# A change to a kernel

A Trainium2 kernel in raw Bass. Each change is traced through the code before it is run; then its result is given, and at the end why.

## The inputs

From the reference program:

~~~python
kernel_name = 'mk_prb_d1_jaxref_r4_515a58'
~~~

The reference program's inputs, by name, type and shape:

~~~text
L0_attn_hidden_states: float32 [1, 2048, 512]
L0_attn_w_qkv: float32 [1536, 512]
L0_attn_w_o: float32 [512, 512]
L0_ffn_gate_W_packed: int32 [4096, 256]
L0_ffn_gate_scales: float32 [4096, 16]
L0_ffn_up_W_packed: int32 [4096, 256]
L0_ffn_up_scales: float32 [4096, 16]
L0_ffn_down_W_packed: int32 [512, 2048]
L0_ffn_down_scales: float32 [512, 128]
~~~

## The kernel

This version passes the check below. Parts that the changes do not touch are left out, as marked.

~~~python
import numpy as np
import concourse.bass as bass
from concourse import mybir
from contextlib import ExitStack
F32 = mybir.dt.float32
F32R = mybir.dt.float32r
BF16 = mybir.dt.bfloat16
F16 = mybir.dt.float16
I32 = mybir.dt.int32
ALU = mybir.AluOpType
ACT = mybir.ActivationFunctionType
AX = mybir.AxisListType
P = 128
S = 2048
H = 512
NH = 16
D = H // NH
MLP = 4096
KT = H // P
TT = S // P
W = 512
TC = S // W
EPS = 1e-5
MASKED = -float(2 ** 100)
NO_MAX = -3.0e38
# ... lines 26 to 30 left out
def norm_and_project(nc, x, wqkv_t, qk_scratch, v_scratch, xn_lo_scratch, xn_hi, xn_lo):
    LOADS = 4
    PER = TT // LOADS
    UNITS_QK = 2 * KT * TC
    UNITS = UNITS_QK + TT
    SLOTS = 4
    with ExitStack() as ctx:
        def sb(name, shape, dt):
            return ctx.enter_context(nc.sbuf_tensor(name, shape, dt))
        def sem(name):
            return ctx.enter_context(nc.semaphore(name))
# ... lines 42 to 45 left out
        ident = sb("ident1", [P, P], F32)
# ... lines 47 to 72 left out
        stored = [sem(f"stored{i}") for i in range(SLOTS)]
# ... lines 74 to 76 left out
        def _(sp):
# ... lines 78 to 87 left out
            for u in range(UNITS):
                sp.wait_ge(hi_made, u + 1)
                if u < UNITS_QK:
                    sp.wait_ge(lo_made, u + 1)
                    ot, tc = divmod(u, TC)
                    rows = slice((ot % KT) * P, (ot % KT + 1) * P)
# ... lines 94 to 107 left out
        def _(pool):
            nc.gpsimd.memset(ident[:, :], 0.0).then_inc(ident_made, 1)
            pool.wait_ge(ident_made, 1)
            nc.gpsimd.affine_select(out=ident[:, :], in_=ident[:, :], compare_op=ALU.not_equal, fill=1.0,
                                    base=0, pattern=[[-1, P]], channel_multiplier=1).then_inc(ident_made, 1)
        @block.scalar
        def _(act):
            def root(i):
                act.wait_ge(stats_made, (2 * PER + 1) * (i + 1))
                cols = slice(i * PER, (i + 1) * PER)
# ... lines 118 to 131 left out
            for u in range(UNITS):
# ... lines 133 to 138 left out
                else:
# ... lines 140 to 142 left out
                    nc.scalar.activation(out_v[:, tt % 2, :], pj[:, u % SLOTS, :], ACT.Copy).then_inc(hi_made, 1)
        @block.vector
        def _(dve):
            def norm(i):
                n = (2 * PER + 1) * i
                cols = slice(i * PER, (i + 1) * PER)
# ... lines 149 to 151 left out
                for k, tt in enumerate(range(i * PER, (i + 1) * PER)):
# ... lines 153 to 155 left out
                nc.vector.tensor_scalar(var_eps[:, cols], mean_var[:, cols, 1], EPS, None,
                                        ALU.add).then_inc(stats_made, 1)
                dve.wait_ge(std_made, i + 1)
                nc.vector.reciprocal(rstd[:, cols], std[:, cols]).then_inc(rstd_made, 1)
                dve.wait_ge(rstd_made, i + 1)
                for tt in range(i * PER, (i + 1) * PER):
                    nc.vector.tensor_scalar(x_sb[:, tt, :], x_sb[:, tt, :], mean_var[:, tt, 0:1],
                                            rstd[:, tt:tt + 1], ALU.subtract, ALU.mult).then_inc(xn_made, 1)
            norm(0)
            for i in range(LOADS):
                if i + 1 < LOADS:
                    norm(i + 1)
                if i > 0:
                    dve.wait_ge(w_hi_made, i)
                    cols = slice((i - 1) * H, i * H)
                    nc.vector.tensor_tensor(w_lo[:, :, cols], w_sb[:, :, cols], w_hi[:, :, cols].bitcast(F32),
                                            ALU.subtract).then_inc(w_lo_made, 1)
                for tt in range(i * PER, (i + 1) * PER):
                    dve.wait_ge(xn_hi_made, tt + 1)
                    cols = slice(tt * P, (tt + 1) * P)
                    nc.vector.tensor_tensor(xn_lo[:, :, cols],
                                            pt[:, tt % 2, :].rearrange("p (k t) -> p k t", k=KT),
                                            xn_hi[:, :, cols].bitcast(F32), ALU.subtract).then_inc(xn_lo_made, 1)
            for u in range(UNITS_QK):
                dve.wait_ge(hi_made, u + 1)
                nc.vector.tensor_tensor(out_lo[:, u % SLOTS, :], pj[:, u % SLOTS, :],
                                        out_hi[:, u % SLOTS, :].bitcast(F32), ALU.subtract).then_inc(lo_made, 1)
        @block.tensor
        def _(pe):
            pe.wait_ge(ident_made, 2)
            for tt in range(TT):
# ... lines 187 to 189 left out
                for kt in range(KT):
                    par, half = divmod(kt, 2)
                    first = 2 * P * half + par
                    last = nc.tensor.transpose(pt[:, tt % 2, kt * P:(kt + 1) * P],
                                               x_sb[:, tt, first:first + 2 * P - 1:2], ident[:, :])
                last.then_inc(transposed, 1)
            pe.wait_ge(xn_lo_made, TT)
            for u in range(UNITS):
                if u % (KT * TC) == 0:
                    pe.wait_ge(w_lo_made, u // (KT * TC) + 1)
                if u >= SLOTS:
                    if u - SLOTS < UNITS_QK:
                        pe.wait_ge(lo_made, u - SLOTS + 1)
                    else:
                        pe.wait_ge(hi_made, u - SLOTS + 1)
                for kt in range(KT):
                    if u < UNITS_QK:
                        ot, tc = divmod(u, TC)
                        o, t = slice(ot * P, (ot + 1) * P), slice(tc * W, (tc + 1) * W)
                        last = mm3(nc, pj[:, u % SLOTS, :], w_hi[:, kt, o], w_lo[:, kt, o],
                                   xn_hi[:, kt, t], xn_lo[:, kt, t], kt == 0, kt == KT - 1)
                    else:
                        tt = u - UNITS_QK
                        o, t = slice(2 * H, 3 * H), slice(tt * P, (tt + 1) * P)
                        last = mm3(nc, pj[:, u % SLOTS, :], xn_hi[:, kt, t], xn_lo[:, kt, t],
# ... lines 215 to 619 stand in the diff
    CHUNKS = MLP // CN
    PAIR = 2
    ROUND = PAIR * TC
    NB = 8
    REP = P // NB
    GELU_A = 0.044715
    GELU_B = 0.7978845608028654
    CODE_SCALE = float(2 ** 14)
    with ExitStack() as ctx:
        acc = acc[:, :].rearrange("p (k t) -> p k t", k=KT)
        def sb(name, shape, dt):
            return ctx.enter_context(nc.sbuf_tensor(name, shape, dt))
        def sem(name):
            return ctx.enter_context(nc.semaphore(name))
        packed = [sb("packed", [P, 3, W], I32)[:, :, :], wo_sb[:, 0:3, :].bitcast(I32)]
# ... lines 635 to 637 left out
        pair = sb("pair", [P, W], I32)
# ... lines 639 to 659 left out
        loaded = [sem(f"ffn_loaded{i}") for i in range(2)]
# ... lines 661 to 677 left out
        def load_chunk(sp, c, par):
            cols = bass.ds(c * CN, CN)
            for m, pk in enumerate((gate_p, up_p)):
                sp.dma_start(packed[par][:, m, :].rearrange("p (k n) -> p k n", k=2),
                             pk[:, cols].rearrange("(k p) n -> p k n", p=P)).then_inc(loaded[par], 16)
            sp.dma_start(packed[par][:, 2, :], down_p[bass.ds(c * P, P), :]).then_inc(loaded[par], 16)
            for b in range(NB):
                rows = slice(b * REP, (b + 1) * REP)
                sp.dma_start(scales[par][rows, :, :].rearrange("p m (k n) -> p m k n", k=2),
                             gate_up_s[:, :, b, cols].partition_broadcast(REP)).then_inc(loaded[par], 16)
                sp.dma_start(down_scales[par][rows, :], down_s[bass.ds(c * NB + b, 1), :].rearrange("a h -> (a h)")
                             .partition_broadcast(REP)).then_inc(loaded[par], 16)
        LOADED = 16 * (3 + 2 * NB)
        @block.sync
        def _(sp):
            load_chunk(sp, 0, 0)
            for tc in range(TC):
                for half in range(2):
                    if tc >= 2:
                        sp.wait_ge(wo_added, 2 * (tc - 2) + half + 1)
                    rows = slice(half * 2 * P, (half + 1) * 2 * P)
# ... lines 699 to 718 left out
        def steps(eng, body):
# ... lines 720 to 727 left out
        def _(act):
            def hi_weights(c, par, m, first=False):
# ... lines 730 to 732 left out
                nc.scalar.activation(w_hi[par][:, m, :, :], weight[:, :, :], ACT.Copy,
                                     scale=CODE_SCALE).then_inc(weight_hi, 1)
# ... lines 735 to 745 left out
            def body(i, j, final, no_weights):
                if not no_weights:
                    c, par, _ = next_chunk(i, j)
# ... lines 749 to 758 left out
        def _(pool):
# ... lines 760 to 772 left out
        def _(dve):
# ... lines 774 to 892 left out
def layer(nc, x, x_t, wqkv_t, wo_t, gate_p, up_p, gate_up_s, down_p, down_s, out_t):
    qk_scratch = nc.dram_tensor("qk_scratch", (2, 2, H, S), F32).ap()
    v_scratch = nc.dram_tensor("v_scratch", (S, NH, D), F32).ap()
    sum_scratch = nc.dram_tensor("sum_scratch", (NH, S), F32).ap()
    rsum_scratch = nc.dram_tensor("rsum_scratch", (NH, S), F32).ap()
    xn_lo_scratch = nc.dram_tensor("xn_lo_scratch", (P, KT, S), F32).ap()
    with nc.sbuf_tensor("xn_hi", [P, KT, S], F32R) as xn_hi:
        with nc.sbuf_tensor("xn_lo_made", [P, KT, S], F32R) as xn_lo:
            norm_and_project(nc, x, wqkv_t, qk_scratch, v_scratch, xn_lo_scratch, xn_hi, xn_lo)
        with (nc.sbuf_tensor("acc", [P, KT * S], F32) as acc,
# ... lines 903 to 907 left out
def kernel(**inputs):
# ... lines 909 to 930 left out
    for name, v in laid.items():
        v = _np.ascontiguousarray(v)
        arrays[f"in_{name}"] = v
        args.append(nc.dram_tensor(f"in_{name}", v.shape, _mybir.dt.from_np(v.dtype), kind="ExternalInput").ap())
    args.append(nc.dram_tensor("out_t", (H, S), _mybir.dt.float32, kind="ExternalOutput").ap())
# ... lines 936 to 938 left out
~~~

## The check

Each version is built for the chip and then run in the instruction-level simulator with its race detector on. The run must end, and the outputs must be finite and agree with the reference within bounds. A version can fail by a data race, a semaphore race, a deadlock, NaN or inf, wrong values, a read of memory that it has not written, or a refusal by the build. The simulator fills memory that was never written with NaN and refuses most reads of bytes that still belong to an earlier tile. The race detector takes semaphore waits and drains, with what follows from them, as order. Queue order serves between TensorE's matmuls and transposes, except in the row-tile case below; on another engine it does not order a compute instruction's write after an earlier compute instruction's read, whatever the distance. It also counts as data races, when nothing orders them, two engines on one PSUM bank and 32-partition quadrant, reads included; two matmuls from different row tiles of one tiling mode into one bank and quadrant; and two Pool instructions in which different Q7 cores both read or both write the same 16 partitions, the cores being counted from each operand's start partition. A wait on an engine's compute instruction covers its earlier compute instructions. Most reads of SBUF or PSUM bytes last written under another tensor's name are refused, padding included.

## Change 1, to the kernel above

~~~diff
--- before.py
+++ after.py
@@ -215,405 +215,412 @@
                                    w_hi[:, kt, o], w_lo[:, kt, o], kt == 0, kt == KT - 1)
                 last.then_inc(projected, 1)
 def attention(nc, qk_scratch, v_scratch, sum_scratch, rsum_scratch, wo_t, wo_sb, attn_t):
-    GROUP = 4
+    PAIRS = NH // 2
+    PB = 2
     ROWS = 3 * D
-    VW = D + 1
-    CAP = W
-    QK_BUFS = GROUP
-    V_BUFS = 2
+    VW = 2 * D
+    ONE = D + 1
     E_BUFS = 4
     LEAD = 2
-    UNITS = [(i, k, min(CAP, P * (i + 1) - k)) for i in range(TT) for k in range(0, P * (i + 1), CAP)]
+    STEPS = [(qc, kt, max(0, kt * P - qc * W)) for qc in range(TC) for kt in range(4 * qc + 4)]
+    NS = len(STEPS)
+    NSTEP = PAIRS * NS
+    ND = NSTEP // 2
+    CHUNK_END = {s: STEPS[s][0] for s in range(NS) if s + 1 == NS or STEPS[s + 1][0] != STEPS[s][0]}
+    CHUNK_START = [next(s for s in range(NS) if STEPS[s][0] == qc) for qc in range(TC)]
+    DIAG = [kt >= 4 * qc for qc, kt, _ in STEPS]
+    UNITS = [(a, i, b, min(W, P * (i + 1) - b * W))
+             for r in range(TC) for i in range(4 * r, 4 * r + 4) for b in range(r + 1) for a in range(2)]
     NU = len(UNITS)
-    STEPS = [(qc, pair, 0 if pair < 2 * qc + 1 else W // 2) for qc in range(TC) for pair in range(2 * qc + 2)]
-    NS = len(STEPS)
-    ND = NS // 2
-    LAST = [s for s in range(NS) if s + 1 == NS or STEPS[s + 1][0] != STEPS[s][0]]
-    CHAIN = 3 * NS // 4
-    BESIDE = {s: [] for s in range(NS)}
-    for u in range(NU):
-        ahead_, s_ = divmod(CHAIN + u * NS // NU, NS)
-        BESIDE[s_].append((2 - ahead_, u))
-    NORMALISE = {(j, s): [] for j in range(GROUP) for s in range(NS)}
-    for n in range(2 * TC):
-        NORMALISE[GROUP - 2, CHAIN + 1 + n // 2].append((n // TC, n % TC, False))
-    for n in range(2 * TC):
-        NORMALISE[GROUP - 1, n + 8].append((2 + n // TC, n % TC, False))
-    for qc in range(TC - 1):
-        NORMALISE[GROUP - 1, LAST[qc] + 5].append((NH // GROUP - 1, qc, True))
+    UNITS_TO = [sum(1 for a, i, b, w in UNITS if i < 4 * r + 4) for r in range(TC)]
+    NUNIT = PAIRS * NU
+    MASKED_UNITS = [n for n in range(NUNIT) if UNITS[n % NU][2] == UNITS[n % NU][1] // 4]
+    FIRST = UNITS_TO[1]
+    DOUBLES_AHEAD = 12
+    unit_end, done = [], FIRST
+    for d in range(ND):
+        done = min(NUNIT, max(done + 4, min(done + 6, 4 * (d + 1) + 4 * DOUBLES_AHEAD)))
+        unit_end.append(done)
+    def units_of(d):
+        return list(range(unit_end[d - 1] if d else FIRST, unit_end[d]))
+    def doubles_with_batch(p, r):
+        last = p * NU + UNITS_TO[r]
+        return -1 if last <= FIRST else next(d for d in range(ND) if unit_end[d] >= last)
+    BATCHES = {d: [] for d in range(-1, ND)}
+    TURNS = {d: [] for d in range(-1, ND)}
+    for p in range(PAIRS):
+        for r in range(TC):
+            BATCHES[doubles_with_batch(p, r)].append((p, r))
+            for a in range(2):
+                first = p * NS + CHUNK_START[r] - LEAD
+                due = first // 2 - 1
+                if r < 2:
+                    due = p * NS // 2 - 4 + r
+                TURNS[max(-1, due)].append((p, r, a))
+    turn_index = {}
+    for d in range(-1, ND):
+        for t in TURNS[d]:
+            turn_index[t] = len(turn_index)
     with ExitStack() as ctx:
         def sb(name, shape, dt):
             return ctx.enter_context(nc.sbuf_tensor(name, shape, dt))
         def sem(name):
             return ctx.enter_context(nc.semaphore(name))
-        q_stack = [sb(f"q_stack{i}", [P, S], F32R) for i in range(QK_BUFS)]
-        k_stack = [sb(f"k_stack{i}", [P, S], F32R) for i in range(QK_BUFS)]
-        v_stack = [sb(f"v_stack{i}", [P, TT, VW], F32) for i in range(V_BUFS)]
+        q_stack = [[sb(f"q_stack{i}{a}", [P, S], F32R) for a in range(2)] for i in range(PB)]
+        k_stack = [[sb(f"k_stack{i}{a}", [P, S], F32R) for a in range(2)] for i in range(PB)]
+        v_stack = [sb(f"v_stack{i}", [P, TT, 2, VW], F32) for i in range(PB)]
         e_sb = sb("e_sb", [P, E_BUFS, 2, W], F32)
-        half_sum = sb("half_sum", [VW, 2, W], F32)
-        denom = sb("denom", [1, 2, W], F32)
+        o_sb = sb("o_sb", [P, 2, W], F32)
         recip = sb("recip", [P, W], F32)
-        COMPACT = 3 * D
-        compact, rcompact = recip[0:COMPACT, 0:W // 2], recip[0:COMPACT, W // 2:]
-        max_part = sb("max_part", [P, TT, TC], F32)
-        row_max = sb("row_max", [P, TT], F32)
-        rest1 = sb("rest1", [P, TT], F32)
-        rest2 = sb("rest2", [P, TT], F32)
-        max_cols = sb("max_cols", [P, TT, P], BF16)
+        rsum_rows = sb("rsum_rows", [P, S], F32)
+        compact = sb("compact", [P, 2 * S // P], F32)
+        rcompact = sb("rcompact", [P, 2 * S // P], F32)
+        max_part = sb("max_part", [P, 2, TT, TC], F32)
+        row_max = sb("row_max", [P, 2, TT], F32)
+        rest1 = sb("rest1", [P, 2, TT], F32)
+        rest2 = sb("rest2", [P, 2, TT], F32)
+        max_cols = sb("max_cols", [P, 2, TT, D], BF16)
         ident = sb("ident_bf", [P, P], BF16)
-        mask_q = sb("mask_q", [P, P], BF16)
-        mask_k = sb("mask_k", [P, 2 * P], BF16)
+        mask_k = sb("mask_k", [P, P], BF16)
+        score_mask = sb("score_mask", [P, W], F32)
+        masked_scores = sb("masked_scores", [P, 2, W], F32)
         p_st = ctx.enter_context(nc.psum_tensor("p_st", [P, 2, 2, W], F32))
         p_s = ctx.enter_context(nc.psum_tensor("p_s", [P, 2, W], F32))
         p_o = ctx.enter_context(nc.psum_tensor("p_o", [P, 2, W], F32))
         consts = sem("consts")
-        minus_one = sem("minus_one")
-        qk_loaded = [sem(f"qk_loaded{i}") for i in range(QK_BUFS)]
-        v_loaded = [sem(f"v_loaded{i}") for i in range(V_BUFS)]
+        filled = sem("filled")
+        o_cleared = sem("o_cleared")
+        qk_loaded = [[sem(f"qk_loaded{i}{a}") for a in range(2)] for i in range(PB)]
+        v_loaded = [sem(f"v_loaded{i}") for i in range(PB)]
         scored = sem("scored")
         maxed = sem("maxed")
-        max_step = sem("max_step")
+        row_maxed = sem("row_maxed")
+        split_step = sem("split_step")
         max_split = sem("max_split")
         max_turned = sem("max_turned")
         max_rows = sem("max_rows")
         st_ready = sem("st_ready")
         exp_done = sem("exp_done")
         pv_done = sem("pv_done")
-        half_copied = sem("half_copied")
-        denom_made = sem("denom_made")
-        o_free = sem("o_free")
-        rows_loaded = [sem(f"rows_loaded{g}") for g in range(NH // GROUP)]
-        last_rows = [sem(f"last_rows{qc}") for qc in range(TC)]
+        o_copied = sem("o_copied")
+        o_stored = [sem(f"o_stored{i}") for i in range(2)]
         sums_loaded = sem("sums_loaded")
         sums_inverted = sem("sums_inverted")
         rsums_out = sem("rsums_out")
+        rows_loaded = sem("rows_loaded")
+        normalised = sem("normalised")
         inverted = sem("inverted")
-        normalised = sem("normalised")
+        divided = sem("divided")
         wo_loaded = sem("wo_loaded")
-        sums_out = [sem(f"sums_out{i}") for i in range(2)]
         block = ctx.enter_context(nc.Block())
-        NC = 6
-        def load_qk(sp, h, par):
-            rows = bass.ds(h * D, D)
-            for strip, part in enumerate((0, 0, 1)):
-                sp.dma_start(q_stack[par][strip * D:(strip + 1) * D, :].bitcast(F32),
-                             qk_scratch[0, part, rows, :]).then_inc(qk_loaded[par], 16)
-            for strip, part in enumerate((0, 1, 0)):
-                sp.dma_start(k_stack[par][strip * D:(strip + 1) * D, :].bitcast(F32),
-                             qk_scratch[1, part, rows, :]).then_inc(qk_loaded[par], 16)
-        sum_rows = [t[:, :].bitcast(F32) for t in (q_stack[0], k_stack[0], q_stack[1], k_stack[1])]
-        def load_row(sp, scratch, h, loaded, cols=slice(0, S)):
-            sp.dma_start(sum_rows[h // GROUP][h % GROUP * D:(h % GROUP + 1) * D, cols],
-                         scratch[h, cols].partition_broadcast(D)).then_inc(loaded, 16)
-        def load_v(sp, h, par):
-            sp.dma_start(v_stack[par][:, :, 0:D],
-                         v_scratch[:, bass.ds(h, 1), :].rearrange("(t p) a d -> p t (a d)", p=P)
-                         ).then_inc(v_loaded[par], 16)
+        NC = 4
+        NF = 2 * 2 * PB + PB
+        def attn_rows(p, a, qc):
+            cols = slice((p // 2) * S + qc * W, (p // 2) * S + (qc + 1) * W)
+            return attn_t[(2 * (p % 2) + a) * D:(2 * (p % 2) + a + 1) * D, cols]
+        def turn_bank(r):
+            return 1 if r == 3 else 0
+        def load_pair(sp, p):
+            for a in range(2):
+                rows = slice((2 * p + a) * D, (2 * p + a + 1) * D)
+                for strip, (q_part, k_part) in enumerate(((0, 0), (0, 1), (1, 0))):
+                    to = slice(strip * D, (strip + 1) * D)
+                    sp.dma_start(q_stack[p % PB][a][to, :].bitcast(F32),
+                                 qk_scratch[0, q_part, rows, :]).then_inc(qk_loaded[p % PB][a], 16)
+                    sp.dma_start(k_stack[p % PB][a][to, :].bitcast(F32),
+                                 qk_scratch[1, k_part, rows, :]).then_inc(qk_loaded[p % PB][a], 16)
+        def load_v(sp, p):
+            for a in range(2):
+                sp.dma_start(v_stack[p % PB][:, :, a, 0:D],
+                             v_scratch[:, 2 * p + a, :].rearrange("(t p) d -> p t d", p=P)
+                             ).then_inc(v_loaded[p % PB], 16)
         @block.sync
         def _(sp):
-            load_qk(sp, 0, 0)
-            load_v(sp, 0, 0)
-            for h in range(1, QK_BUFS - 1):
-                load_qk(sp, h, h)
+            load_pair(sp, 0)
+            load_v(sp, 0)
+            load_pair(sp, 1)
+            load_v(sp, 1)
             sp.dma_start(wo_sb[:, :, :], wo_t.rearrange("(k p) o -> p k o", p=P)).then_inc(wo_loaded, 16)
-            def invert_sums(h, heads):
-                n = 1 if h else 0
-                for sums in sums_out:
-                    sp.wait_ge(sums, 16 * (TC // 2 * (h + heads) + 1))
-                sp.dma_start(compact[:, 0:heads * S // COMPACT],
-                             sum_scratch[h:h + heads, :].rearrange("h (a b) -> (h a) b", b=heads * S // COMPACT)
+            def store_chunk(p, qc):
+                c = p * TC + qc
+                sp.wait_ge(o_copied, c + 1)
+                for a in range(2):
+                    rows = 2 * a * D
+                    sp.dma_start(attn_rows(p, a, qc), o_sb[rows:rows + D, c % 2, :]).then_inc(o_stored[c % 2], 16)
+                    sp.dma_start(sum_scratch[2 * p + a:2 * p + a + 1, qc * W:(qc + 1) * W],
+                                 o_sb[rows + D:rows + ONE, c % 2, :]).then_inc(o_stored[c % 2], 16)
+            def load_sums(p):
+                for stored in o_stored:
+                    sp.wait_ge(stored, 64 * (p + 1) * (TC // 2))
+                if p:
+                    sp.wait_ge(sums_inverted, p)
+                sp.dma_start(compact[:, :], sum_scratch[2 * p:2 * p + 2, :].rearrange("h (a b) -> (h a) b", b=2 * S // P)
                              ).then_inc(sums_loaded, 16)
-                sp.wait_ge(sums_inverted, n + 1)
-                sp.dma_start(rsum_scratch[h:h + heads, :].rearrange("h (a b) -> (h a) b", b=heads * S // COMPACT),
-                             rcompact[:, 0:heads * S // COMPACT]).then_inc(rsums_out, 16)
-                sp.wait_ge(rsums_out, 16 * (n + 1))
-            def rows_for_normalisation(j):
-                if j == 1:
-                    invert_sums(0, 3 * GROUP)
-                    for h in range(2 * GROUP):
-                        load_row(sp, rsum_scratch, h, rows_loaded[h // GROUP])
-                elif j == 2:
-                    for h in range(2 * GROUP, 3 * GROUP):
-                        load_row(sp, rsum_scratch, h, rows_loaded[2])
-                else:
-                    invert_sums(3 * GROUP, GROUP - 1)
-                    for h in range(3 * GROUP, NH - 1):
-                        load_row(sp, rsum_scratch, h, rows_loaded[3])
-            def group(g, last):
-                for j in range(GROUP):
-                    h = g * GROUP + j
-                    sp.wait_ge(pv_done, h * NS + E_BUFS)
-                    if not (last and j + QK_BUFS - 1 >= GROUP):
-                        load_qk(sp, h + QK_BUFS - 1, (j + QK_BUFS - 1) % QK_BUFS)
-                    if not (last and j + 1 >= GROUP):
-                        load_v(sp, h + 1, (j + 1) % V_BUFS)
-                    for qc in range(TC):
-                        sp.wait_ge(denom_made, h * TC + qc + 3)
-                        sp.dma_start(sum_scratch[bass.ds(h, 1), qc * W:(qc + 1) * W],
-                                     denom[:, qc % 2, :]).then_inc(sums_out[qc % 2], 16)
-                        if last and qc == 0 and j > 0:
-                            rows_for_normalisation(j)
-                        if last and j == GROUP - 1:
-                            sp.wait_ge(sums_out[qc % 2], 16 * (h * (TC // 2) + qc // 2 + 2))
-                            load_row(sp, sum_scratch, h, last_rows[qc], slice(qc * W, (qc + 1) * W))
-            sp.sem_inc(sums_out[0], 16)
-            sp.sem_inc(sums_out[1], 16)
-            with sp.Fori(0, NH // GROUP - 1) as g:
-                group(g, False)
-            group(NH // GROUP - 1, True)
+            def load_reciprocals(p):
+                sp.wait_ge(sums_inverted, p + 1)
+                sp.dma_start(rsum_scratch[2 * p:2 * p + 2, :].rearrange("h (a b) -> (h a) b", b=2 * S // P),
+                             rcompact[:, :]).then_inc(rsums_out, 16)
+                sp.wait_ge(rsums_out, 16 * (p + 1))
+                if p >= 2:
+                    sp.wait_ge(normalised, TC * (p - 1))
+                for a in range(2):
+                    rows = (2 * (p % 2) + a) * D
+                    sp.dma_start(rsum_rows[rows:rows + D, :],
+                                 rsum_scratch[2 * p + a, :].partition_broadcast(D)).then_inc(rows_loaded, 16)
+            for p in range(PAIRS):
+                if 0 < p < PAIRS - 1:
+                    sp.wait_ge(st_ready, p * NS)
+                    load_pair(sp, p + 1)
+                    sp.wait_ge(pv_done, p * NS)
+                    load_v(sp, p + 1)
+                if p > 0:
+                    store_chunk(p - 1, TC - 1)
+                    load_sums(p - 1)
+                    load_reciprocals(p - 1)
+                if p < PAIRS - 1:
+                    for qc in range(TC - 1):
+                        store_chunk(p, qc)
             sp.wait_ge(wo_loaded, 16)
-        def ahead(g, j, s, steps, last):
-            dj, s = divmod(s + steps, NS)
-            if last and j + dj >= GROUP:
-                return None
-            return g * GROUP + j + dj, (j + dj) % GROUP, s
         @block.gpsimd
         def _(pool):
             nc.gpsimd.memset(ident[:, :], 0.0).then_inc(consts, 1)
-            nc.gpsimd.memset(mask_q[:, :], 0.0).then_inc(consts, 1)
-            nc.gpsimd.memset(mask_k[:, 0:P], MASKED).then_inc(consts, 1)
-            nc.gpsimd.memset(mask_k[:, P:], 0.0).then_inc(consts, 1)
-            nc.gpsimd.memset(max_cols[:, :, :], 0.0).then_inc(consts, 1)
-            nc.gpsimd.memset(max_part[:, :, :], NO_MAX).then_inc(consts, 1)
+            nc.gpsimd.memset(score_mask[:, :], 0.0).then_inc(consts, 1)
+            nc.gpsimd.memset(mask_k[:, :], 0.0).then_inc(consts, 1)
+            nc.gpsimd.memset(max_cols[:, :, :, :], 0.0).then_inc(consts, 1)
             pool.wait_ge(consts, NC)
             nc.gpsimd.affine_select(out=ident[:, :], in_=ident[:, :], compare_op=ALU.not_equal, fill=1.0,
                                     base=0, pattern=[[-1, P]], channel_multiplier=1).then_inc(consts, 1)
-            nc.gpsimd.affine_select(out=mask_q[:, :], in_=mask_q[:, :], compare_op=ALU.is_ge, fill=MASKED,
-                                    base=0, pattern=[[-1, P]], channel_multiplier=1).then_inc(consts, 1)
-            nc.gpsimd.affine_select(out=mask_k[:, P:], in_=mask_k[:, P:], compare_op=ALU.is_ge, fill=MASKED,
+            nc.gpsimd.affine_select(out=score_mask[:, W - P:], in_=score_mask[:, W - P:], compare_op=ALU.is_ge,
+                                    fill=MASKED, base=0, pattern=[[-1, P]], channel_multiplier=1).then_inc(consts, 1)
+            nc.gpsimd.affine_select(out=mask_k[:, :], in_=mask_k[:, :], compare_op=ALU.is_ge, fill=MASKED,
                                     base=0, pattern=[[1, P]], channel_multiplier=-1).then_inc(consts, 1)
             pool.wait_ge(consts, NC + 3)
-            for n, k in enumerate(k_stack):
-                nc.gpsimd.memset(k[ROWS:P, :].bitcast(F32), 0.0).then_inc(minus_one, 1)
-                pool.wait_ge(minus_one, 2 * n + 1)
-                nc.gpsimd.memset(k[ROWS:ROWS + 3, :].bitcast(F32), -1.0).then_inc(minus_one, 1)
-                pool.wait_ge(minus_one, 2 * n + 2)
-            for v in v_stack:
-                nc.gpsimd.memset(v[:, :, D:VW], 1.0).then_inc(minus_one, 1)
+            n = 0
+            for i in range(PB):
+                for k in k_stack[i]:
+                    nc.gpsimd.memset(k[ROWS:P, :].bitcast(F32), 0.0).then_inc(filled, 1)
+                    pool.wait_ge(filled, n + 1)
+                    nc.gpsimd.memset(k[ROWS:ROWS + 3, :].bitcast(F32), -1.0).then_inc(filled, 1)
+                    pool.wait_ge(filled, n + 2)
+                    n += 2
+                nc.gpsimd.memset(v_stack[i][:, :, :, D:VW], 1.0).then_inc(filled, 1)
+                n += 1
+                pool.wait_ge(filled, n)
+            def split(p, r, before):
+                n = p * TC + r
+                tiles = slice(4 * r, 4 * r + 4)
+                pool.wait_ge(row_maxed, n + 1)
+                if before:
+                    pool.wait_ge(normalised, before)
+                if p:
+                    pool.wait_ge(max_turned, turn_index[p - 1, r, 1] + 1)
+                nc.gpsimd.tensor_copy(max_cols[:, :, tiles, 0], row_max[:, :, tiles]).then_inc(split_step, 1)
+                pool.wait_ge(split_step, 4 * n + 1)
+                nc.gpsimd.tensor_tensor(rest1[:, :, tiles], row_max[:, :, tiles], max_cols[:, :, tiles, 0],
+                                        ALU.subtract).then_inc(split_step, 1)
+                pool.wait_ge(split_step, 4 * n + 2)
+                nc.gpsimd.tensor_copy(max_cols[:, :, tiles, 1], rest1[:, :, tiles]).then_inc(split_step, 1)
+                pool.wait_ge(split_step, 4 * n + 3)
+                nc.gpsimd.tensor_tensor(rest2[:, :, tiles], rest1[:, :, tiles], max_cols[:, :, tiles, 1],
+                                        ALU.subtract).then_inc(split_step, 1)
+                pool.wait_ge(split_step, 4 * n + 4)
+                nc.gpsimd.tensor_copy(max_cols[:, :, tiles, 2], rest2[:, :, tiles]).then_inc(max_split, 1)
+            def normalise(p, qc, before):
+                rows = slice(2 * (p % 2) * D, (2 * (p % 2) + 2) * D)
+                here = attn_t[rows, (p // 2) * S + qc * W:(p // 2) * S + (qc + 1) * W]
+                pool.wait_ge(rows_loaded, 32 * (p + 1))
+                pool.wait_ge(max_split, before)
+                if p * TC + qc:
+                    pool.wait_ge(normalised, p * TC + qc)
+                nc.gpsimd.tensor_tensor(here, here, rsum_rows[rows, qc * W:(qc + 1) * W],
+                                        ALU.mult).then_inc(normalised, 1)
+            splits = products = 0
+            for d in range(-1, ND):
+                for p, r in BATCHES[d]:
+                    split(p, r, products)
+                    splits += 1
+                p, s = divmod(2 * d, NS)
+                if p > 0 and s in (14, 16, 26, 28):
+                    normalise(p - 1, products % TC, splits)
+                    products += 1
         @block.scalar
         def _(act):
-            def max_row(h, par, r):
-                act.wait_ge(max_turned, h * TC + r + 1)
-                nc.scalar.activation(q_stack[par][ROWS:P, r * W:(r + 1) * W], p_o[ROWS:P, 0, :],
+            def max_row(p, r, a):
+                act.wait_ge(max_turned, turn_index[p, r, a] + 1)
+                nc.scalar.activation(q_stack[p % PB][a][ROWS:P, r * W:(r + 1) * W], p_o[ROWS:P, turn_bank(r), :],
                                      ACT.Copy).then_inc(max_rows, 1)
-            def exps(h, s):
-                qc, pair, q0 = STEPS[s]
-                w = W - q0
-                act.wait_ge(st_ready, h * NS + s + 1)
-                act.wait_ge(pv_done, h * NS + s + 1)
-                nc.scalar.activation(e_sb[:, s % E_BUFS, :, 0:w], p_st[:, s % 2, :, 0:w], ACT.Exp,
+            def exps(g):
+                w = W - STEPS[g % NS][2]
+                act.wait_ge(st_ready, g + 1)
+                if g >= E_BUFS:
+                    act.wait_ge(pv_done, g - E_BUFS + 1)
+                nc.scalar.activation(e_sb[:, g % E_BUFS, :, 0:w], p_st[:, g % 2, :, 0:w], ACT.Exp,
                                      scale=SCALE).then_inc(exp_done, 1)
-            def copy_half(h, s):
-                qc = STEPS[s][0]
-                act.wait_ge(pv_done, h * NS + s + 1 + E_BUFS)
-                nc.scalar.activation(half_sum[:, qc % 2, :], p_o[0:VW, qc % 2, :],
-                                     ACT.Copy).then_inc(half_copied, 1)
-            act.sem_inc(exp_done, 2)
-            for r in range(TC):
-                max_row(0, 0, r)
-            for s in range(LEAD):
-                exps(0, s)
-            def group(g, last):
-                for j in range(GROUP):
-                    h = g * GROUP + j
-                    final = last and j == GROUP - 1
-                    for d in range(ND):
-                        for s in (2 * d, 2 * d + 1):
-                            if (at := ahead(g, j, s, LEAD, last)) is not None:
-                                exps(at[0], at[2])
-                        if d >= ND - 2 and not final:
-                            for r in (2 * (d - ND + 2), 2 * (d - ND + 2) + 1):
-                                max_row(h + 1, (j + 1) % QK_BUFS, r)
-                        if 2 * d + 1 in LAST:
-                            copy_half(h, 2 * d + 1)
-            with act.Fori(0, NH // GROUP - 1) as g:
-                group(g, False)
-            group(NH // GROUP - 1, True)
+            def copy_out(p, qc):
+                c = p * TC + qc
+                act.wait_ge(pv_done, p * NS + CHUNK_START[qc] + 4 * (qc + 1))
+                if c >= 2:
+                    act.wait_ge(o_stored[c % 2], 64 * (c // 2))
+                nc.scalar.activation(o_sb[0:VW + ONE, c % 2, :], p_o[0:VW + ONE, qc % 2, :],
+                                     ACT.Copy).then_inc(o_copied, 1)
+            for t in TURNS[-1]:
+                max_row(*t)
+            for g in range(LEAD):
+                exps(g)
+            for d in range(ND):
+                p, s = divmod(2 * d - 1, NS)
+                if d and s in CHUNK_END:
+                    if p < PAIRS - 1:
+                        copy_out(p, CHUNK_END[s])
+                for g in (2 * d + LEAD, 2 * d + LEAD + 1):
+                    if g < NSTEP:
+                        exps(g)
+                for t in TURNS[d]:
+                    max_row(*t)
         @block.vector
         def _(dve):
-            dve.wait_ge(consts, NC)
-            dve.sem_inc(o_free, 2)
-            dve.sem_inc(denom_made, 2)
-            def unit_max(h, u):
-                i, k, w = UNITS[u]
-                dve.wait_ge(scored, h * NU + u + 1)
-                nc.vector.reduce_max(max_part[:, i, k // CAP:k // CAP + 1],
-                                     p_s[:, u % 2, 0:w], AX.X).then_inc(maxed, 1)
-            def split_max(h, first=False):
-                dve.wait_ge(maxed, (h + 1) * NU + 2)
-                if not first:
-                    dve.wait_ge(max_turned, h * TC)
-                nc.vector.reduce_max(row_max[:, :], max_part[:, :, :], AX.X).then_inc(max_step, 1)
-                dve.wait_ge(max_step, h * 5 + 1)
-                nc.vector.tensor_copy(max_cols[:, :, ROWS], row_max[:, :]).then_inc(max_step, 1)
-                dve.wait_ge(max_step, h * 5 + 2)
-                nc.vector.tensor_tensor(rest1[:, :], row_max[:, :], max_cols[:, :, ROWS],
-                                        ALU.subtract).then_inc(max_step, 1)
-                dve.wait_ge(max_step, h * 5 + 3)
-                nc.vector.tensor_copy(max_cols[:, :, ROWS + 1], rest1[:, :]).then_inc(max_step, 1)
-                dve.wait_ge(max_step, h * 5 + 4)
-                nc.vector.tensor_tensor(rest2[:, :], rest1[:, :], max_cols[:, :, ROWS + 1],
-                                        ALU.subtract).then_inc(max_step, 1)
-                dve.wait_ge(max_step, h * 5 + 5)
-                nc.vector.tensor_copy(max_cols[:, :, ROWS + 2], rest2[:, :]).then_inc(max_split, 1)
-            def add_halves(g, h, j, qc):
-                dve.wait_ge(half_copied, h * TC + qc + 1)
-                nc.vector.tensor_tensor(attn_t[j * D:(j + 1) * D, bass.ds(g * S + qc * W, W)],
-                                        p_o[2 * D:3 * D, qc % 2, :], half_sum[0:D, qc % 2, :],
-                                        ALU.add).then_inc(o_free, 1)
-                dve.wait_ge(sums_out[qc % 2], (h * 2 + qc // 2 + 1) * 16)
-                nc.vector.tensor_tensor(denom[:, qc % 2, :], p_o[3 * D:3 * D + 1, qc % 2, :],
-                                        half_sum[D:VW, qc % 2, :], ALU.add).then_inc(denom_made, 1)
-            for u in range(NU):
-                unit_max(0, u)
-            split_max(0, first=True)
-            for s in range(CHAIN, NS):
-                for heads, u in BESIDE[s]:
-                    unit_max(heads - 1, u)
-            def invert_compact(n, heads):
-                dve.wait_ge(sums_loaded, 16 * (n + 1))
-                if n:
-                    dve.wait_ge(rsums_out, 16 * n)
-                cols = slice(0, heads * S // COMPACT)
-                nc.vector.reciprocal(rcompact[:, cols], compact[:, cols]).then_inc(sums_inverted, 1)
-            def normalise(g, qc, last_head):
-                cols = slice(qc * W, (qc + 1) * W)
-                heads = slice(0, P) if g < NH // GROUP - 1 else slice(P - D, P) if last_head else slice(0, P - D)
-                factor = sum_rows[g][heads, cols]
-                if last_head:
-                    dve.wait_ge(last_rows[qc], 16)
-                    if qc:
-                        dve.wait_ge(normalised, qc)
-                    nc.vector.reciprocal(recip[heads, :], factor).then_inc(inverted, 1)
-                    factor = recip[heads, :]
-                    dve.wait_ge(inverted, qc + 1)
-                    dve.wait_ge(o_free, (NH - 1) * TC + qc + 3)
+            nc.vector.memset(p_o[:, :, :], 0.0).then_inc(o_cleared, 1)
+            dve.wait_ge(consts, NC + 3)
+            def unit_max(n):
+                a, i, b, w = UNITS[n % NU]
+                part = max_part[:, a, i, b:b + 1]
+                dve.wait_ge(scored, n + 1)
+                if b == i // 4:
+                    m = MASKED_UNITS.index(n)
+                    if m >= 2:
+                        dve.wait_ge(maxed, MASKED_UNITS[m - 2] + 1)
+                    nc.vector.tensor_tensor_reduce(out=masked_scores[:, m % 2, 0:w], in0=p_s[:, n % 2, 0:w],
+                                                   in1=score_mask[:, W - w:], scale=1.0, scalar=NO_MAX, op0=ALU.add,
+                                                   op1=ALU.max, accum_out=part).then_inc(maxed, 1)
                 else:
-                    dve.wait_ge(rows_loaded[g], 16 * min(GROUP, NH - 1 - g * GROUP))
-                chunk = attn_t[heads, g * S + qc * W:g * S + (qc + 1) * W]
-                last = nc.vector.tensor_tensor(chunk, chunk, factor, ALU.mult)
-                if last_head:
-                    last.then_inc(normalised, 1)
-            def group(g, last):
-                for j in range(GROUP):
-                    h = g * GROUP + j
-                    for s in range(NS):
-                        if last and (j, s) in ((1, 6), (GROUP - 1, 6)):
-                            invert_compact(j // 2, 3 * GROUP if j == 1 else GROUP - 1)
-                        if last:
-                            for piece in NORMALISE[j, s]:
-                                normalise(*piece)
-                        if s == CHAIN and not (last and j + 1 >= GROUP):
-                            split_max(h + 1)
-                        for heads, u in BESIDE[s]:
-                            if not (last and j + heads >= GROUP):
-                                unit_max(h + heads, u)
-                        if s - 2 in LAST:
-                            add_halves(g, h, j, STEPS[s - 2][0])
-                    add_halves(g, h, j, TC - 1)
-                if last:
-                    normalise(g, TC - 1, True)
-            with dve.Fori(0, NH // GROUP - 1) as g:
-                group(g, False)
-            group(NH // GROUP - 1, True)
+                    nc.vector.reduce_max(part, p_s[:, n % 2, 0:w], AX.X).then_inc(maxed, 1)
+            def join_parts(p, r):
+                tiles = slice(4 * r, 4 * r + 4)
+                dve.wait_ge(maxed, p * NU + UNITS_TO[r])
+                if p:
+                    dve.wait_ge(max_split, (p - 1) * TC + r + 1)
+                nc.vector.reduce_max(row_max[:, :, tiles], max_part[:, :, tiles, 0:r + 1], AX.X).then_inc(row_maxed, 1)
+            def invert_sums(p):
+                dve.wait_ge(sums_loaded, 16 * (p + 1))
+                if p:
+                    dve.wait_ge(rsums_out, 16 * p)
+                nc.vector.reciprocal(rcompact[:, :], compact[:, :]).then_inc(sums_inverted, 1)
+            def divide(qc):
+                p = PAIRS - 1
+                dve.wait_ge(pv_done, p * NS + CHUNK_START[qc] + 4 * (qc + 1))
+                if qc:
+                    dve.wait_ge(divided, 2 * qc)
+                nc.vector.reciprocal(recip[:, :], p_o[:, qc % 2, :]).then_inc(inverted, 1)
+                dve.wait_ge(inverted, qc + 1)
+                for a in range(2):
+                    rows = 2 * a * D
+                    nc.vector.tensor_tensor(attn_rows(p, a, qc), p_o[rows:rows + D, qc % 2, :],
+                                            recip[rows + D:rows + VW, :], ALU.mult).then_inc(divided, 1)
+            for n in range(FIRST):
+                unit_max(n)
+                for p, r in BATCHES[-1]:
+                    if n + 1 == UNITS_TO[r]:
+                        join_parts(p, r)
+            for d in range(ND):
+                p, s = divmod(2 * d - 1, NS)
+                if p == PAIRS - 1 and s in CHUNK_END:
+                    divide(CHUNK_END[s])
+                if p and s == 7:
+                    invert_sums(p - 1)
+                for n in units_of(d):
+                    unit_max(n)
+                for p, r in BATCHES[d]:
+                    join_parts(p, r)
+            divide(TC - 1)
         @block.tensor
         def _(pe):
-            pe.sem_inc(pv_done, E_BUFS)
+            def scores(n):
+                p, u = divmod(n, NU)
+                a, i, b, w = UNITS[u]
+                if u < 2:
+                    pe.wait_ge(qk_loaded[p % PB][a], 96 * (p // PB + 1))
+                if n >= 2:
+                    pe.wait_ge(maxed, n - 1)
+                nc.tensor.matmul(p_s[:, n % 2, 0:w], q_stack[p % PB][a][0:ROWS, i * P:(i + 1) * P],
+                                 k_stack[p % PB][a][0:ROWS, b * W:b * W + w], start=True, stop=True
+                                 ).then_inc(scored, 1)
+            def turn_max(p, r, a):
+                pe.wait_ge(max_split, p * TC + r + 1)
+                if r < 2:
+                    if p:
+                        pe.wait_ge(o_copied, (p - 1) * TC + 3)
+                elif p < PAIRS - 1:
+                    pe.wait_ge(o_copied, p * TC + r - 1)
+                else:
+                    pe.wait_ge(divided, 2 * (r - 1))
+                if turn_index[p, r, a]:
+                    pe.wait_ge(max_rows, turn_index[p, r, a])
+                for t in range(W // P):
+                    last = nc.tensor.matmul(p_o[ROWS:P, turn_bank(r), t * P:(t + 1) * P],
+                                            max_cols[:, a, 4 * r + t, :], ident[:, :], start=True, stop=True)
+                last.then_inc(max_turned, 1)
+            def scores_t(g):
+                p, s = divmod(g, NS)
+                qc, kt, q0 = STEPS[s]
+                if kt == 0:
+                    pe.wait_ge(max_rows, turn_index[p, qc, 1] + 1)
+                if g >= 2:
+                    pe.wait_ge(exp_done, g - 1)
+                for a in range(2):
+                    last = nc.tensor.matmul(p_st[:, g % 2, a, 0:W - q0], k_stack[p % PB][a][:, kt * P:(kt + 1) * P],
+                                            q_stack[p % PB][a][:, qc * W + q0:(qc + 1) * W], start=True,
+                                        stop=not DIAG[s])
+                if DIAG[s]:
+                    for a in range(2):
+                        last = nc.tensor.matmul(p_st[:, g % 2, a, 0:P], ident[:, :], mask_k[:, :], start=False,
+                                                stop=True)
+                last.then_inc(st_ready, 1)
+            def product_v(g):
+                p, s = divmod(g, NS)
+                qc, kt, q0 = STEPS[s]
+                c = p * TC + qc
+                if s == 0:
+                    pe.wait_ge(v_loaded[p % PB], 32 * (p // PB + 1))
+                if kt == 0:
+                    pe.wait_ge(max_rows, max(i for t, i in turn_index.items() if t[0] == p and t[1] <= max(1, qc)) + 1)
+                    if c >= 2:
+                        if p < PAIRS - 1 or qc < 2:
+                            pe.wait_ge(o_copied, c - 1)
+                        else:
+                            pe.wait_ge(divided, 2 * (qc - 1))
+                pe.wait_ge(exp_done, g + 1)
+                width = ONE if p < PAIRS - 1 else VW
+                for a in range(2):
+                    last = nc.tensor.matmul(p_o[a * VW:a * VW + width, qc % 2, q0:], v_stack[p % PB][:, kt, a, 0:width],
+                                            e_sb[:, g % E_BUFS, a, 0:W - q0], start=kt == 0, stop=s in CHUNK_END)
+                last.then_inc(pv_done, 1)
             pe.wait_ge(consts, NC + 3)
-            def scores(h, par, u):
-                i, k, w = UNITS[u]
-                diagonal = k + w == P * (i + 1)
-                pe.wait_ge(maxed, h * NU + u + 1)
-                last = nc.tensor.matmul(p_s[:, u % 2, 0:w], q_stack[par][0:ROWS, i * P:(i + 1) * P],
-                                        k_stack[par][0:ROWS, k:k + w], start=True, stop=not diagonal)
-                if diagonal:
-                    last = nc.tensor.matmul(p_s[:, u % 2, w - P:w], ident[:, :], mask_q[:, :],
-                                            start=False, stop=True)
-                last.then_inc(scored, 1)
-            def turn_max(h, r):
-                if r == 0:
-                    pe.wait_ge(max_split, h + 1)
-                    pe.wait_ge(o_free, h * TC + 1)
-                    pe.wait_ge(denom_made, h * TC + 1)
-                pe.wait_ge(max_rows, h * TC + r + 1)
-                for t in range(W // P):
-                    last = nc.tensor.matmul(p_o[:, 0, t * P:(t + 1) * P], max_cols[:, r * (W // P) + t, :],
-                                            ident[:, :], start=True, stop=True)
-                last.then_inc(max_turned, 1)
-            def scores_t(h, par, s):
-                qc, pair, q0 = STEPS[s]
-                w = W - q0
-                if pair == 0:
-                    pe.wait_ge(max_rows, h * TC + qc + 2)
-                pe.wait_ge(exp_done, h * NS + s + 1)
-                for t in range(2):
-                    kt = 2 * pair + t
-                    diagonal = kt * P >= qc * W
-                    last = nc.tensor.matmul(p_st[:, s % 2, t, 0:w], k_stack[par][:, kt * P:(kt + 1) * P],
-                                            q_stack[par][:, qc * W + q0:(qc + 1) * W], start=True,
-                                            stop=not diagonal)
-                    if diagonal:
-                        last = nc.tensor.matmul(p_st[:, s % 2, t, 0:(t + 1) * P], ident[:, :],
-                                                mask_k[:, (1 - t) * P:], start=False, stop=True)
-                last.then_inc(st_ready, 1)
-            def product_v(h, par, s):
-                qc, pair, q0 = STEPS[s]
-                w = W - q0
-                if pair == 0:
-                    pe.wait_ge(o_free, h * TC + qc + 1)
-                    pe.wait_ge(denom_made, h * TC + qc + 1)
-                if s == 0:
-                    pe.wait_ge(max_rows, (h + 1) * TC + 1)
-                pe.wait_ge(exp_done, h * NS + s + 3)
-                for t in range(2):
-                    last = nc.tensor.matmul(p_o[2 * t * D:2 * t * D + VW, qc % 2, q0:], v_stack[par][:, 2 * pair + t, :],
-                                            e_sb[:, s % E_BUFS, t, 0:w], start=pair == 0, stop=s in LAST)
-                last.then_inc(pv_done, 1)
-            pe.sem_inc(maxed, 2)
-            pe.sem_inc(max_rows, 1)
-            for u in range(NU):
-                if u == 0:
-                    pe.wait_ge(qk_loaded[0], 96)
-                scores(0, 0, u)
-            for r in range(TC):
-                turn_max(0, r)
-            pe.wait_ge(minus_one, 2 * QK_BUFS + V_BUFS)
-            for s in range(LEAD):
-                scores_t(0, 0, s)
-            for s in range(CHAIN, NS):
-                for heads, u in BESIDE[s]:
-                    if u == 0:
-                        pe.wait_ge(qk_loaded[heads - 1], 96)
-                    scores(heads - 1, heads - 1, u)
-            def scores_beside(g, j, s, last):
-                for heads, u in BESIDE[s]:
-                    if last and j + heads >= GROUP:
-                        continue
-                    par = (j + heads) % QK_BUFS
-                    if u == 0:
-                        pe.wait_ge(qk_loaded[par], (g + (j + heads) // QK_BUFS + 1) * 96)
-                    scores(g * GROUP + j + heads, par, u)
-            def group(g, last):
-                for j in range(GROUP):
-                    h = g * GROUP + j
-                    turns = not (last and j + 1 >= GROUP)
-                    pe.wait_ge(v_loaded[j % V_BUFS], (g * (GROUP // V_BUFS) + j // V_BUFS + 1) * 16)
-                    for d in range(ND):
-                        s = 2 * d
-                        scores_beside(g, j, s, last)
-                        for n in (s, s + 1):
-                            if (at := ahead(g, j, n, LEAD, last)) is not None:
-                                scores_t(*at)
-                        if turns and d >= ND - 2:
-                            turn_max(h + 1, 2 * (d - ND + 2))
-                        scores_beside(g, j, s + 1, last)
-                        product_v(h, j % V_BUFS, s)
-                        product_v(h, j % V_BUFS, s + 1)
-                        if turns and d >= ND - 2:
-                            turn_max(h + 1, 1 + 2 * (d - ND + 2))
-            with pe.Fori(0, NH // GROUP - 1) as g:
-                group(g, False)
-            group(NH // GROUP - 1, True)
+            for n in range(FIRST):
+                scores(n)
+            pe.wait_ge(o_cleared, 1)
+            for t in TURNS[-1]:
+                turn_max(*t)
+            pe.wait_ge(filled, NF)
+            for g in range(LEAD):
+                scores_t(g)
+            for d in range(ND):
+                units = units_of(d)
+                spread = [units[i * len(units) // 4:(i + 1) * len(units) // 4] for i in range(4)]
+                for i in range(2):
+                    for n in spread[i]:
+                        scores(n)
+                    if 2 * d + LEAD + i < NSTEP:
+                        scores_t(2 * d + LEAD + i)
+                for n in spread[2]:
+                    scores(n)
+                for t in TURNS[d][0::2]:
+                    turn_max(*t)
+                for g in (2 * d, 2 * d + 1):
+                    product_v(g)
+                for t in TURNS[d][1::2]:
+                    turn_max(*t)
+                for n in spread[3]:
+                    scores(n)
 def project_and_feed_forward(nc, x_t, xn_lo_scratch, gate_p, up_p, gate_up_s, down_p, down_s, xn_hi, xn_lo, wo_sb,
                              acc, out_t):
     CN = 2 * P
~~~

### Trace

1. Hunks, in order. There is one hunk, which replaces `attention`.
- Constants: heads go in `PAIRS` of two. `STEPS`, `UNITS`, `unit_end`, `BATCHES`, `TURNS` and `turn_index` are computed at build time.
- Buffers: `v_stack` widened; `o_sb`, `rsum_rows`, `score_mask` and `masked_scores` new; `half_sum`, `denom` and `mask_q` gone. PSUM is `p_st` (4 banks), `p_s` (2), `p_o` (2).
- Semaphores: `o_copied`, `o_stored`, `split_step`, `row_maxed`, `divided`, `filled` and `o_cleared` are new; `o_free`, `half_copied` and all pre-increments go.
- Queues: SP stores chunks and loads sums; Pool splits maxima and normalises; ACT copies out; DVE takes masked maxima, inverts sums and divides pair 7; PE is unrolled.

2. Tables. `NS` = 4+8+12+16 = 40, `NSTEP` = 320, `ND` = 160, `CHUNK_START` = 0, 4, 12, 24, chunk ends 3, 11, 23, 39. `NU` = 80, `UNITS_TO` = 8, 24, 48, 80, `FIRST` = 24. `unit_end` is 30, 36, ... 96 at d=11, then 4(d+1)+48, reaching 640 at d=147. For p≥2 the batches (p,0..3) fall at d = 20p-11, 20p-7, 20p-1, 20p+7. Turns fall at 20p-4, 20p-3, 20p+4, 20p+10. Pair 0 batches r=2,3 land at d=3 and 9, turns at 4 and 10. Every batch precedes its turn.

3. Space. New attention tensors per partition: q/k 65536, v 16384, e 16384, `o_sb` 4096, `recip` 2048, `rsum_rows` 8192, masks and scores 6400, `max_cols` 2048, ident 256, small ones 1152; 122496 in all. With `xn_hi` 32768, `acc` 32768 and `wo_sb` 8192 the sum is 196224, under about 208 KiB. The line that allocates `wo_sb` is left out. PSUM is exactly 8 banks.

4. Does a turn destroy an open product? `p_o[a * VW:a * VW+width...]` with a=1 covers partitions 64..96, so it touches quadrant 3, where `turn_max` writes with `start=True`. The Trainium skill's PSUM page says a first matmul clears the bank's bits over its quadrants. Turns r=0,1 use bank 0 after `o_copied` ≥ 4(p-1)+3, when chunk (p-1,2) is out; chunk 3 runs in bank 1. Turn r=2 uses bank 0 after chunk 0 is copied; r=3 uses bank 1 after chunk 1. The next product there waits on `max_rows` for all turns with r ≤ max(1,qc). For p=7, `divided` ≥ 2 and ≥ 4 take that role. No overlap.

5. Bank conflicts among engines. ACT `max_row` reads quadrant 3 of the turn's bank; the next turn waits `max_rows`, and products of that bank wait likewise. Product c waits `o_copied` ≥ c-1, which is chunk c-2. DVE touches `p_o` only in the opening memset (`o_cleared` awaited by PE) and in `divide`, after `pv_done`. `p_s` waits `maxed` n-1, `p_st` waits `exp_done` g-1; both cover the unit two back.

6. Unwritten reads. `copy_out` reads partitions 0:97 though products write 0..32 and 64..96; rows 33..63 come from the `p_o` memset. In pair 7 `width` is 64, so `reciprocal(recip, p_o)` sees written values on all rows. Numerator rows are inverted too, but the multiply uses only `recip[rows + D:rows + VW]`. An exact zero numerator would give inf there; nothing makes one systematically.

7. Masks. `score_mask[:, W - w:]` places the triangle in the last 128 columns, w = 128(i%4+1). `mask_k` keeps query ≥ key on the first 128 columns from q0. Both match the causal orientation. `tensor_tensor_reduce` has one PSUM and one SBUF input, so the one-PSUM-input rule holds; its builder is not printed.

8. Is `max_part` overwritten while `join_parts` still reads? Both are on DVE, whose queue order does not serve here. Units of pair p+1, r=0 start at d=20p+8; turn (p,0) stands at 20p-4 on PE and waits `max_split`, which follows `row_maxed`. So `dve.wait_ge(scored, n + 1)` carries the order. For r=3, turn (p,3) is at 20p+10 and the units come after 20p+19. For pair 0, turns are at -1, 4, 10, and pair 1's first unit is at d=9, with r=3 units from d=20. Ordered. `row_max` itself waits `max_split` of the previous pair.

9. Pool cores. `normalise` starts at partition 0 or 64 with 64 rows, so at 64 cores 0-3 handle what cores 4-7 handle in `split`. `pool.wait_ge(max_split, before)` and `pool.wait_ge(normalised, before)` separate the two kinds; normalises wait on each other. Fills start at 96, and each is followed by a `filled` wait; total 2(2·2)+2 = 10 = `NF`. Split steps count 4 per split, in batch order. `max_cols` is rewritten after `max_turned` for (p-1,r,1).

10. Chunk store. Four DMAs give 64 per chunk; ACT at c=2 waits 64, at c=27 waits 832, all earlier stores of that parity. `load_sums(p)` waits 128(p+1) on both. Only one chunk per parity is in flight, so no partial mix meets a wait. The destination `attn_t` must not be float32r, since a sync-queue DMA cannot cast. The call is left out, but its `p (k t)` column layout and the `acc` argument handed on to the feed-forward point to `acc`, which is F32.

11. Could `rows_loaded` be met by two pairs' loads mixed? Loads for pair p are issued only after `sums_inverted` p+1, on DVE at d=20p+24. DVE got there through units that PE issued after turn (p+1,0) at 20p+16, which needs split (p+1,0), which stands after `normalise(p-1, ...)` at 20p+7. That one waited for 32p. So the earlier loads are complete; no mix. `rsum_rows` reuse waits `normalised` ≥ 4(p-1).

12. Deadlock. Take pair p mid-run. DVE stops in `invert_sums(p-1)` at d=20p+4, needing SP's store of chunk (p-1,3), copied by ACT at d=20p after products of d=20p-1. PE has passed those. SP's earlier waits `st_ready` and `pv_done` ≥ 40p are also met. Pool's normalise at 20p+7 needs only that inversion, and split (p,3) precedes it. Copy (p,2) at 20p+12 needs store (p,0), after the inversion. Within a turn double, PE issues turn 0, products, turn 1; ACT does its exps, then both rows; each wait looks backwards. `divide(0)` at d=142 needs products of d=141, whose units DVE has finished.

13. Stack reuse. `load_pair(p+1)` follows `st_ready` ≥ 40p, `load_v` follows `pv_done` ≥ 40p; qk waits 96(p//2+1) = 6 DMAs each, v waits 32. `max_row` writes rows 96:128 only. `compact`, `rcompact` and `recip` are guarded by `sums_inverted`, `rsums_out` and `divided`.

14. Weighing. No fault was found. The riskiest access is the turn sharing quadrant 3 of `p_o` with the sum row, closed by `pe.wait_ge(o_copied, p * TC + r - 1)` with the `max_rows` wait in `product_v`. What remains is the unseen builder of `tensor_tensor_reduce`. The forecast is a pass.

Verdict before the run: it passes the check (chance of passing: 81 in 100).

### Result

The version passed the check. It also gave the right result on a Trainium2 chip.

## Why change 1 passed

A near version failed with a data race:

~~~text
RaceCondition: Single-core race (core 0)
WRITE(masked_scores) without proper synchronization with prior op WRITE(masked_scores) which is DVE instruction #108, but this WRITE is only synchronized with DVE instructions through #107.
[cut]
~~~

From that version to this one (the hunks that bear on the fault; 13 others are left out):

~~~diff
--- before.py
+++ after.py
@@ -236,4 +235,5 @@
     UNITS_TO = [sum(1 for a, i, b, w in UNITS if i < 4 * r + 4) for r in range(TC)]
     NUNIT = PAIRS * NU
+    MASKED_UNITS = [n for n in range(NUNIT) if UNITS[n % NU][2] == UNITS[n % NU][1] // 4]
     FIRST = UNITS_TO[1]
     DOUBLES_AHEAD = 12
@@ -282,6 +282,7 @@
         max_cols = sb("max_cols", [P, 2, TT, D], BF16)
         ident = sb("ident_bf", [P, P], BF16)
+        mask_k = sb("mask_k", [P, P], BF16)
         score_mask = sb("score_mask", [P, W], F32)
-        masked_scores = sb("masked_scores", [P, W], F32)
+        masked_scores = sb("masked_scores", [P, 2, W], F32)
         p_st = ctx.enter_context(nc.psum_tensor("p_st", [P, 2, 2, W], F32))
         p_s = ctx.enter_context(nc.psum_tensor("p_s", [P, 2, W], F32))
@@ -486,5 +487,8 @@
                 dve.wait_ge(scored, n + 1)
                 if b == i // 4:
-                    nc.vector.tensor_tensor_reduce(out=masked_scores[:, 0:w], in0=p_s[:, n % 2, 0:w],
+                    m = MASKED_UNITS.index(n)
+                    if m >= 2:
+                        dve.wait_ge(maxed, MASKED_UNITS[m - 2] + 1)
+                    nc.vector.tensor_tensor_reduce(out=masked_scores[:, m % 2, 0:w], in0=p_s[:, n % 2, 0:w],
                                                    in1=score_mask[:, W - w:], scale=1.0, scalar=NO_MAX, op0=ALU.add,
                                                    op1=ALU.max, accum_out=part).then_inc(maxed, 1)
~~~

The tightest new access is the DVE scratch write `out=masked_scores[:, m % 2, 0:w]`. Masked units come in adjacent pairs (a=0, then a=1, same i and b), both on DVE. The check takes semaphore waits and drains as order and names queue order as serving only between TensorE instructions; its sentence on other engines speaks of a write after a read, and the message shows that queue order does not order these two writes either.

What bounds it: `scores(n)` on PE does `pe.wait_ge(maxed, n - 1)`, so `dve.wait_ge(scored, n + 1)` proves units up to n-2 finished, but not n-1.

The near version wrote one slot, `masked_scores[:, 0:w]`, with no further wait. Unit n-1's write was therefore open. The message says exactly this: the prior writer is DVE #108, and the new write is synchronized only through #107. That pair is likely two adjacent masked units; the message names only #108 and the tensor.

Here the tensor has two slots, so a slot's last writer is masked unit m-2, numbered at most n-2. `dve.wait_ge(maxed, MASKED_UNITS[m - 2] + 1)` states that order, and the PE chain already implies it. The second slot is thus the essential change; two slots without the explicit wait is not run.

The deciding rule comes from the check and the message. The Trainium skill speaks of same-engine read-after-write without a semaphore, not of this write-after-write.

The trace in hindsight. No step opened the `masked_scores` slot, where the near version broke. Step 5 found the needed fact, that the wait covers "the unit two back", but applied it only to the PSUM buffers `p_s` and `p_st`; step 7 looked at mask orientation and operands. Step 14's choice, the turn in quadrant 3, is sound but is not where the near version failed.

Step 9 is false in "Fills start at 96": eight of the ten do, but the two `memset(v_stack[i][:, :, :, D:VW], 1.0)` fills start at 0. The `filled` waits still close it.

Step 7 left the `tensor_tensor_reduce` builder open and step 10 the left-out call; the pass settles both. Step 6's "nothing makes one systematically" is a guess; the pass shows only that it did no harm for these inputs.

To carry over. When a change adds a scratch output on DVE that nothing reads, compare how many units back the existing waits reach with how many slots the scratch has: a wait reaching two back needs two slots.
